# A change to a kernel

A Trainium2 kernel in Tile for eight cores. Each change is traced through the code before it is run; then its result is given, and at the end why.

## The inputs

From the reference program:

~~~python
kernel_name = 'mk_decoder_preln_d1_seqx_r4_3567b8'
~~~

The reference program's inputs, by name, type and shape, before any split over the cores:

~~~text
x: bfloat16 [64, 256, 256]
ctx_1024: bfloat16 [64, 120, 256]
L0_attn_W: bfloat16 [768, 256]
L0_attn_b: bfloat16 [768]
L0_xattn_Wq: bfloat16 [256, 256]
L0_xattn_Wkv: bfloat16 [32, 256]
L0_xattn_Wc: bfloat16 [256, 256]
L0_ffn_W_router: bfloat16 [256, 4]
L0_ffn_W1: bfloat16 [4, 256, 1024]
L0_ffn_b1: bfloat16 [4, 1024]
L0_ffn_Wo: bfloat16 [1024, 256]
L0_ffn_bo: bfloat16 [256]
L0_ffn_ln_gamma: bfloat16 [256]
L0_ffn_ln_beta: bfloat16 [256]
~~~

## The kernel

This version passes the check below. Parts that the changes do not touch are left out, as marked.

~~~python
from concourse import bass, mybir
from concourse.masks import make_identity
from concourse.kernels.custom_comms.mesh import tile_mesh_allgather_device
BF = mybir.dt.bfloat16
F32 = mybir.dt.float32
ALU = mybir.AluOpType
ACTF = mybir.ActivationFunctionType
AX = mybir.AxisListType
GROUPS = [list(range(8))]
NB = 8
M = 120
SCALE = 0.25
NEG = -1.0e30
EARLY = 2
LIMIT_SELF = 3600.0 / 540
LIMIT_CROSS = 3600.0 * 16 / 270
def input_shard_spec():
    return {}
class Consts:
    pass
def load_consts(tc, nc, ins, cp, wp):
    c = Consts()
    c.ident = cp.tile([128, 128], BF, name="ident")
    make_identity(nc, c.ident[:])
    c.w_raw = wp.tile([128, 6, 256], BF, name="w_raw")
    nc.scalar.dma_start(out=c.w_raw[:], in_=ins["L0_attn_W"][:, :].rearrange("(i p) c -> p i c", p=128))
    brow = wp.tile([1, 512], BF, name="brow")
# ... lines 28 to 30 left out
    c.wq_raw = wp.tile([128, 2, 256], BF, name="wq_raw")
    nc.scalar.dma_start(out=c.wq_raw[:], in_=ins["L0_xattn_Wq"][:, :].rearrange("(i p) c -> p i c", p=128))
    c.wkv_raw = wp.tile([32, 256], BF, name="wkv_raw")
    nc.scalar.dma_start(out=c.wkv_raw[:], in_=ins["L0_xattn_Wkv"][:, :])
    c.wc_raw = wp.tile([128, 2, 256], BF, name="wc_raw")
    nc.scalar.dma_start(out=c.wc_raw[:], in_=ins["L0_xattn_Wc"][:, :].rearrange("(i p) c -> p i c", p=128))
    c.wr = cp.tile([128, 2, 4], BF, name="wr")
    c.rows = wp.tile([1, 2, 256], BF, name="rows")
    c.bo = cp.tile([128, 256], BF, name="bo")
    nc.gpsimd.memset(c.bo[:], 0.0)
    c.w1 = cp.tile([128, 4, 2, 1024], BF, name="w1")
    c.wo = cp.tile([128, 8, 256], BF, name="wo")
    c.b1 = cp.tile([128, 1024], BF, name="b1")
    nc.gpsimd.memset(c.b1[:], 0.0)
    c.ohT = [cp.tile([128, 256], BF, name=f"ohT{i}") for i in range(NB)]
    for i in range(NB):
        nc.gpsimd.memset(c.ohT[i][:], 0.0)
    c.sel = cp.tile([128, 4, 128], BF, name="sel")
    c.ones = cp.tile([128, 256], BF, name="ones")
    nc.vector.memset(c.ones[:], 1.0)
    c.kz = [cp.tile([128, 2, 8, 256], BF, name=f"kz{i}") for i in range(3)]
    nc.vector.memset(c.kz[0][:], 0.0)
    c.prio = cp.tile([128, 2, 4], F32, name="prio")
    for e in range(4):
        nc.gpsimd.memset(c.prio[:, :, e:e + 1], float(4 - e))
    c.mhalf = cp.tile([128, 2], F32, name="mhalf")
    nc.gpsimd.memset(c.mhalf[:], -0.5)
    c.eps = cp.tile([128, 2], F32, name="eps")
    nc.gpsimd.memset(c.eps[:, 0:1], 1e-5)
    nc.gpsimd.memset(c.eps[:, 1:2], 0.0)
    c.wkeo = cp.tile([128, 2, 2, 4, 32], BF, name="wkeo")
    nc.gpsimd.memset(c.wkeo[:], 0.0)
    return c
def load_late(nc, ins, c):
    nc.sync.dma_start(out=c.wr[:], in_=ins["L0_ffn_W_router"][:, :].rearrange("(k p) e -> p k e", p=128))
    nc.sync.dma_start(out=c.rows[:, 0, :], in_=ins["L0_ffn_ln_gamma"][:].unsqueeze(0))
    nc.sync.dma_start(out=c.rows[:, 1, :], in_=ins["L0_ffn_ln_beta"][:].unsqueeze(0))
    nc.sync.dma_start(out=c.bo[0:1, :], in_=ins["L0_ffn_bo"][:].unsqueeze(0))
    nc.sync.dma_start(out=c.b1[0:4, :], in_=ins["L0_ffn_b1"][:, :])
def load_w1(nc, ins, c, e):
    nc.sync.dma_start(out=c.w1[:, e, :, :], in_=ins["L0_ffn_W1"][e, :, :].rearrange("(k p) i -> p k i", p=128))
    if e == 3:
        nc.sync.dma_start(out=c.wo[:], in_=ins["L0_ffn_Wo"][:, :].rearrange("(i p) o -> p i o", p=128))
def transposed_weight(nc, ps, c, dst, src, lo, hi, act=False):
    for i in range(lo, hi):
        pt = ps.tile([128, 2, 128], BF, tag="mm", name="wt_ps")
        for k in range(2):
            nc.tensor.transpose(pt[:, k, :], src[:, i, k * 128:(k + 1) * 128], c.ident[:])
        if act and i % 2:
            nc.scalar.copy(out=dst[:, :, i * 128:(i + 1) * 128], in_=pt[:])
        else:
            nc.vector.tensor_copy(out=dst[:, :, i * 128:(i + 1) * 128], in_=pt[:])
def prep_biases(nc, cp, ps, c):
    c.wT = cp.tile([128, 2, 768], BF, name="wT")
    c.bqv = cp.tile([128, 2], F32, name="bqv")
    pt = ps.tile([128, 2, 1], F32, tag="mm", name="bq_ps")
    for i in range(2):
        nc.tensor.matmul(pt[:, i, :], lhsT=c.brow[:, i * 128:(i + 1) * 128], rhs=c.ones[0:1, 0:1], start=True, stop=True)
    nc.vector.tensor_copy(out=c.bqv[:], in_=pt[:, :, 0])
    c.bvb = cp.tile([128, 2, 256], F32, name="bvb")
    pb = ps.tile([128, 2, 256], F32, tag="mm", name="bv_ps")
    for j in range(2):
        nc.tensor.matmul(pb[:, j, :], lhsT=c.ones[0:1, 0:128], rhs=c.brow[:, 256:512], start=True, stop=True)
    nc.vector.tensor_copy(out=c.bvb[:], in_=pb[:])
def prep_xattn_weights(nc, cp, ps, c):
    c.wqT = cp.tile([128, 2, 256], BF, name="wqT")
    transposed_weight(nc, ps, c, c.wqT, c.wq_raw, 0, 2)
    c.wcT = cp.tile([128, 2, 256], BF, name="wcT")
    transposed_weight(nc, ps, c, c.wcT, c.wc_raw, 0, 2)
    c.wkvT = cp.tile([128, 2, 32], BF, name="wkvT")
    pt = ps.tile([128, 2, 32], BF, tag="mm", name="wkvt_ps")
# ... lines 102 to 108 left out
def prep_late(nc, cp, ps, c):
    for e in range(4):
        nc.gpsimd.tensor_copy(out=c.sel[:, e, :], in_=c.ident[:, e:e + 1].to_broadcast([128, 128]))
    c.gb = cp.tile([128, 2, 256], F32, name="gb")
    gps = ps.tile([128, 2, 256], F32, tag="mm", name="gb_ps")
    nc.tensor.matmul(gps[:], lhsT=c.ones[0:1, 0:128], rhs=c.rows[:], start=True, stop=True)
    nc.vector.tensor_copy(out=c.gb[:], in_=gps[:])
def ln_stats(nc, wk, x, tag):
    st = wk.tile([128, 2, 6], F32, tag=tag + "st", name="ln_st")
    mv = wk.tile([128, 2, 2], F32, tag=tag + "mv", name="ln_mv")
    for j in range(2):
        nc.vector.bn_stats(out=st[:, j, :], in_=x[:, j, :])
        nc.vector.bn_aggr(out=mv[:, j, :], in_=st[:, j, :])
    return mv
def rstd_act(nc, wk, c, mv, tag, ret=False):
    r = wk.tile([128, 2], F32, tag=tag + "rs", name="rs")
    nc.scalar.activation(out=r[:], in_=mv[:, :, 1], func=ACTF.Ln, bias=c.eps[:, 0:1])
    last = nc.scalar.activation(out=r[:], in_=r[:], func=ACTF.Exp, scale=-0.5)
    return (r, last) if ret else r
def rstd_pool(nc, wk, c, mv, eps, tag):
    r = wk.tile([128, 2], F32, tag=tag + "rs", name="rs")
    nc.vector.tensor_scalar(out=r[:], in0=mv[:, :, 1], scalar1=eps, scalar2=None, op0=ALU.add)
    nc.gpsimd.tensor_tensor(out=r[:], in0=r[:], in1=c.mhalf[:], op=ALU.pow)
    return r
def ln_apply(eng, x, mv, r, out):
    for j in range(2):
        eng.tensor_scalar(out=out[:, j, :], in0=x[:, j, :], scalar1=mv[:, j, 0:1], scalar2=r[:, j:j + 1],
                          op0=ALU.subtract, op1=ALU.mult)
def transpose_tokens(nc, wk, ps, c, src, tag, bufs=None):
    pt = ps.tile([128, 2, 256], BF, tag="mm", name="tt_ps")
    for j in range(2):
        for k in range(2):
            nc.tensor.transpose(pt[:, k, j * 128:(j + 1) * 128], src[:, j, k * 128:(k + 1) * 128], c.ident[:])
    dst = wk.tile([128, 2, 256], BF, tag=tag, name=tag, bufs=bufs)
    nc.vector.tensor_copy(out=dst[:], in_=pt[:])
    return dst
def normalize_half(nc, wk, pv, out):
    r = wk.tile([128, 2, 8, 1], F32, tag="nh_r", name="nh_r")
    nc.vector.reciprocal(out=r[:], in_=pv[:, :, :, 16:17])
    nc.vector.tensor_tensor(out=out.rearrange("p j (h d) -> p j h d", h=8), in0=pv[:, :, :, 0:16],
                            in1=r[:].to_broadcast([128, 2, 8, 16]), op=ALU.mult)
class Phase1:
    def __init__(self, nc, wk, pst, ps, c, xin, cin, x1, x2, st):
        self.nc, self.wk, self.pst, self.ps, self.c = nc, wk, pst, ps, c
        self.xin, self.cin, self.x1, self.x2, self.st = xin, cin, x1, x2, st
        self.d = [{} for _ in range(NB)]
        self.steps = []
    def at(self, slot, prio, fn, *a):
        self.steps.append((slot, prio, len(self.steps), fn, a))
    def plan(self):
        for b in range(NB):
            t = 12 * b
            if b > 0:
                offs = (1, 2, 3, 4, 5, 6, 8) if b == 1 else (t - 20, t - 19, t - 15, t - 13, t - 12, t - 10, t - 9)
                fns = (self.p_stats, self.p_rstd, self.p_apply, self.p_trans, self.p_q, self.p_k, self.p_v)
                for o, fn in zip(offs, fns):
                    self.at(o, 5, fn, b)
            for m in range(2):
                for i in range(4):
                    s0 = t + 6 * m + i
                    self.at(s0 - 1, 0, self.a_s, b, m, i)
                    self.at(s0, 1, self.a_exp, b, m, i)
                    self.at(s0 + 2, 2, self.a_pv, b, m, i)
                self.at(t + 6 * m + 6, 3, self.a_norm, b, m)
            u = t + 12
            self.at(t + 7, 6, self.ctx_kvt, b)
            self.at(t + 10, 6, self.ctx_mk, b)
            self.at(u + 1, 4, self.b_stats, b)
            self.at(u + 2, 4, self.b_rstd, b)
            self.at(u + 3, 4, self.b_apply, b)
            self.at(u + 4, 4, self.b_trans, b)
            self.at(u + 5, 4, self.b_q, b)
            self.at(u + 6, 4, self.b_pick, b)
            self.at(u + 9, 3, self.b_count, b)
            for m in range(2):
                for i in range(2):
                    s0 = u + 10 + 6 * m + i
                    self.at(s0 - 1, 0, self.l_s, b, m, i)
                    self.at(s0, 1, self.l_exp, b, m, i)
                    self.at(s0 + 1, 2, self.l_pv, b, m, i)
                self.at(u + 10 + 6 * m + 3, 3, self.l_norm, b, m)
            w = u + 20
            self.at(w, 4, self.o_trans, b)
            self.at(w + 1, 4, self.o_proj, b)
            self.at(w + 2, 4, self.r_stats, b)
            self.at(w + 3, 4, self.r_rstd, b)
            self.at(w + 4, 4, self.r_apply, b)
            self.at(w + 5, 4, self.r_trans, b)
            self.at(w + 7, 7, self.r_logits, b)
            self.at(w + 9, 7, self.r_onehot, b)
    def run(self):
        for _, _, _, fn, a in sorted(self.steps, key=lambda e: e[:3]):
            fn(*a)
    def p_stats(self, b):
        self.d[b]["mv"] = ln_stats(self.nc, self.wk, self.xin[b], "a")
    def p_rstd(self, b):
        self.d[b]["r"] = rstd_act(self.nc, self.wk, self.c, self.d[b]["mv"], "a")
    def p_apply(self, b):
        d = self.d[b]
        d["xn"] = self.wk.tile([128, 2, 256], BF, tag="xna", name="xna", bufs=2)
        ln_apply(self.nc.vector, self.xin[b], d["mv"], d["r"], d["xn"])
    def p_trans(self, b):
        d = self.d[b]
        d["xnT"] = transpose_tokens(self.nc, self.wk, self.ps, self.c, d["xn"], "xnTa", 2)
    def p_q(self, b):
        self.p_qk(b, 0)
    def p_k(self, b):
        self.p_qk(b, 1)
    def p_qk(self, b, which):
        nc, c, d = self.nc, self.c, self.d[b]
        xnT = d["xnT"]
        pq = self.ps.tile([128, 2, 256], F32, tag="mm", name="pq")
        for m in range(2):
            for k in range(2):
# ... lines 223 to 225 left out
        if which == 0:
            d["q"] = self.wk.tile([128, 2, 256], BF, tag="qT", name="qT")
            nc.vector.tensor_tensor(out=d["q"][:], in0=pq[:], in1=c.bqv[:].unsqueeze(2).to_broadcast([128, 2, 256]),
                                    op=ALU.add)
        else:
            kz = d["kz"] = c.kz[b % 3]
            kT = self.wk.tile([128, 2, 256], BF, tag="kT", name="kT", bufs=2)
            nc.vector.tensor_copy(out=kT[:], in_=pq[:])
            for h in range(8):
                eng = nc.scalar if b == 0 and h % 2 else nc.sync
                eng.dma_start(out=kz[16 * h:16 * h + 16, :, h, :], in_=kT[16 * h:16 * h + 16, :, :])
    def p_v(self, b):
        nc, c, d = self.nc, self.c, self.d[b]
        xnT = d["xnT"]
        v = d["v"] = self.wk.tile([128, 2, 16, 17], BF, tag="v", name="v")
        nc.gpsimd.memset(v[:, :, :, 16:17], 1.0)
        pvv = self.ps.tile([128, 2, 256], F32, tag="mm", name="pvv")
        for s in range(2):
            for k in range(2):
                nc.tensor.matmul(pvv[:, s, :], lhsT=xnT[:, k, s * 128:(s + 1) * 128], rhs=c.wT[:, k, 512:768],
                                 start=(k == 0), stop=(k == 1))
        nc.vector.tensor_tensor(out=v[:, :, :, 0:16], in0=pvv[:].rearrange("p s (h d) -> p s h d", h=16),
                                in1=c.bvb[:].rearrange("p s (h d) -> p s h d", h=16), op=ALU.add)
    def a_s(self, b, m, i):
        nc, d = self.nc, self.d[b]
        kz, q = d["kz"], d["q"]
        sp = d["sp", m, i] = self.ps.tile([128, 2, 512], F32, tag="S", name="sp")
        for e in range(2):
            h = i * 2 + e
            nc.tensor.matmul(sp[:, e, 128:384], lhsT=kz[:, m, h, 0:128], rhs=q[:, m, 0:256], start=True, stop=True)
            nc.tensor.matmul(sp[:, e, 0:128], lhsT=kz[:, m, h, 128:256], rhs=q[:, m, 128:256], start=True, stop=True)
    def a_exp(self, b, m, i):
        nc, d = self.nc, self.d[b]
        sp = d.pop(("sp", m, i))
        pT = d["pT", m, i] = self.wk.tile([128, 2, 3, 128], BF, tag="pT", name="pT", bufs=5)
        nc.scalar.activation(out=pT[:].rearrange("p h b t -> p h (b t)"), in_=sp[:, :, 0:384], func=ACTF.Exp,
                             scale=SCALE)
        nc.gpsimd.affine_select(out=pT[:, :, 0:2, :], in_=pT[:, :, 0:2, :], pattern=[[0, 2], [0, 2], [1, 128]],
                                compare_op=ALU.is_ge, fill=0.0, base=0, channel_multiplier=-1)
    def a_pv(self, b, m, i):
        nc, d = self.nc, self.d[b]
        if i == 0:
            d["pva"] = self.ps.tile([128, 2, 8, 17], F32, tag="pv", name="pva")
        pv, v = d["pva"], d["v"]
        pT = d.pop(("pT", m, i))
        for gi in range(2):
            hl = i * 2 + gi
            h = m * 8 + hl
            nc.tensor.matmul(pv[:, 0, hl, :], lhsT=pT[:, gi, 1, :], rhs=v[:, 0, h, :], start=True, stop=True)
            nc.tensor.matmul(pv[:, 1, hl, :], lhsT=pT[:, gi, 2, :], rhs=v[:, 0, h, :], start=True, stop=False)
            nc.tensor.matmul(pv[:, 1, hl, :], lhsT=pT[:, gi, 0, :], rhs=v[:, 1, h, :], start=False, stop=True)
    def a_norm(self, b, m):
        nc, d = self.nc, self.d[b]
        at = self.wk.tile([128, 2, 128], F32, tag="at", name="at", bufs=2)
        normalize_half(nc, self.wk, d["pva"], at[:])
        if m == 0:
            self.x1[b] = self.wk.tile([128, 2, 256], F32, tag="x1", name="x1", bufs=4)
        cs = slice(m * 128, m * 128 + 128)
        nc.gpsimd.tensor_tensor(out=self.x1[b][:, :, cs], in0=at[:], in1=self.xin[b][:, :, cs], op=ALU.add)
    def ctx_kvt(self, b):
        nc, c, d, ctx = self.nc, self.c, self.d[b], self.cin[:, b, :]
        pt = self.ps.tile([128, 2, M], BF, tag="mm", name="ct_ps")
        for k in range(2):
            nc.tensor.transpose(pt[:, k, :], ctx[:, k * 128:(k + 1) * 128], c.ident[0:M, 0:M])
        d["kvT"] = self.wk.tile([128, 2, M], BF, tag="kvT", name="kvT")
        nc.vector.tensor_copy(out=d["kvT"][:], in_=pt[:])
    def ctx_mk(self, b):
        nc, c, d = self.nc, self.c, self.d[b]
        kvT = d["kvT"]
        mk = d["mk"] = self.wk.tile([128, 2, M], BF, tag="mk", name="mk")
        pm = self.ps.tile([128, 2 * M + 16], F32, tag="mm", name="mk_ps")
        for eo in range(2):
            for k in range(2):
                nc.tensor.matmul(pm[:, eo * M:(eo + 1) * M], lhsT=c.wkeo[:, k, eo, :, :].rearrange("p g d -> p (g d)"),
                                 rhs=kvT[:, k, :], start=(k == 0), stop=(k == 1))
        for k in range(2):
            nc.tensor.matmul(pm[0:M, 2 * M:2 * M + 16], lhsT=kvT[:, k, :], rhs=c.wkvT[:, k, 16:32], start=(k == 0),
                             stop=(k == 1))
        nc.vector.tensor_copy(out=mk[:], in_=pm[:, 0:2 * M].rearrange("p (e m) -> p e m", e=2))
        nc.gpsimd.tensor_tensor(out=self.bound.sq[:, b, :], in0=mk[0:16, 0, :], in1=mk[0:16, 0, :], op=ALU.mult)
        d["vx"] = self.wk.tile([M, 17], F32, tag="vx", name="vx")
        nc.gpsimd.memset(d["vx"][:, 16:17], 1.0)
        nc.vector.tensor_copy(out=d["vx"][:, 0:16], in_=pm[0:M, 2 * M:2 * M + 16])
    def b_stats(self, b):
        self.d[b]["mv"] = ln_stats(self.nc, self.wk, self.x1[b], "b")
    def b_rstd(self, b):
        self.d[b]["r"] = rstd_act(self.nc, self.wk, self.c, self.d[b]["mv"], "b")
    def b_apply(self, b):
        d = self.d[b]
        d["xn"] = self.wk.tile([128, 2, 256], BF, tag="xnb", name="xnb", bufs=2)
        ln_apply(self.nc.vector, self.x1[b], d["mv"], d["r"], d["xn"])
    def b_trans(self, b):
        d = self.d[b]
        d["xnT"] = transpose_tokens(self.nc, self.wk, self.ps, self.c, d["xn"], "xnTb")
    def b_q(self, b):
        nc, c, d = self.nc, self.c, self.d[b]
        xnT = d["xnT"]
        pq = self.ps.tile([128, 2, 256], F32, tag="mm", name="pq2")
        for m in range(2):
            for k in range(2):
                nc.tensor.matmul(pq[:, m, :], lhsT=c.wqT[:, k, m * 128:(m + 1) * 128], rhs=xnT[:, k, :],
                                 start=(k == 0), stop=(k == 1))
        d["qT"] = self.wk.tile([128, 2, 256], BF, tag="qT2", name="qT2")
        nc.scalar.copy(out=d["qT"][:], in_=pq[:])
    def b_pick(self, b):
        nc, wk, d = self.nc, self.wk, self.d[b]
        qT, kvT = d["qT"], d["kvT"]
        sc = self.ps.tile([128, 2, M], F32, tag="mm", name="sc")
# ... lines 334 to 337 left out
        mx = wk.tile([128, 2, 1], F32, tag="xmx", name="xmx")
        nc.vector.reduce_max(out=mx[:], in_=sc[:], axis=AX.X)
        oh = d["oh"] = wk.tile([128, 2, M], BF, tag="xoh", name="xoh")
        nc.vector.tensor_tensor(out=oh[:], in0=sc[:], in1=mx[:].to_broadcast([128, 2, M]), op=ALU.is_equal)
        nm = wk.tile([128, 2, 1], F32, tag="xnm", name="xnm")
        nc.vector.reduce_sum(out=nm[:], in_=oh[:], axis=AX.X)
        nrb = d["nrb"] = wk.tile([128, 2, 1], BF, tag="xnrb", name="xnrb")
        with nc.allow_low_precision(reason="1/ties is a reciprocal of a small integer"):
            nc.vector.reciprocal(out=nrb[:], in_=nm[:])
    def b_count(self, b):
        nc, d = self.nc, self.d[b]
        cn = self.ps.tile([M, 1], F32, tag="mm", name="cn")
        for j in range(2):
            nc.tensor.matmul(cn[:], lhsT=d["oh"][:, j, :], rhs=d["nrb"][:, j, :], start=(j == 0), stop=(j == 1))
        d["vc"] = self.wk.tile([M, 17], BF, tag="vc", name="vc")
        nc.vector.tensor_scalar(out=d["vc"][:], in0=d["vx"][:], scalar1=cn[:], scalar2=None, op0=ALU.mult)
    def l_s(self, b, m, i):
        nc, d = self.nc, self.d[b]
        sp = d["lp", m, i] = self.ps.tile([M, 2, 2, 256], F32, tag="S", name="lp")
        for eo in range(2):
            for gi in range(2):
                rows = slice(32 * (i * 2 + gi), 32 * (i * 2 + gi) + 32)
                nc.tensor.matmul(sp[:, gi, eo, :], lhsT=d["mk"][rows, eo, :], rhs=d["qT"][rows, m, :], start=True,
                                 stop=True)
    def l_exp(self, b, m, i):
        nc, d = self.nc, self.d[b]
        sp = d.pop(("lp", m, i))
        pT = d["pX", m, i] = self.wk.tile([M, 4, 256], BF, tag="pX", name="pX")
        self.last = nc.scalar.activation(out=pT[:].rearrange("p h t -> p (h t)"), in_=sp[:].rearrange("p a b t -> p (a b t)"),
                             func=ACTF.Exp, scale=SCALE)
    def l_pv(self, b, m, i):
        nc, d = self.nc, self.d[b]
        if i == 0:
            d["pvb"] = self.ps.tile([128, 2, 8, 17], F32, tag="pv", name="pvb")
        pT = d.pop(("pX", m, i))
        for hh in range(4):
            for j in range(2):
                nc.tensor.matmul(d["pvb"][:, j, i * 4 + hh, :], lhsT=pT[:, hh, j * 128:(j + 1) * 128], rhs=d["vc"][:],
                                 start=True, stop=True)
    def l_norm(self, b, m):
        d = self.d[b]
        if m == 0:
            d["ao"] = self.wk.tile([128, 2, 256], BF, tag="ao", name="ao", bufs=2)
        normalize_half(self.nc, self.wk, d["pvb"], d["ao"][:, :, m * 128:m * 128 + 128])
    def o_trans(self, b):
        d = self.d[b]
        d["aoT"] = transpose_tokens(self.nc, self.wk, self.ps, self.c, d["ao"], "aoT", 2)
    def o_proj(self, b):
        nc, c, d = self.nc, self.c, self.d[b]
        py = self.ps.tile([128, 2, 256], F32, tag="mm", name="py")
        for j in range(2):
            for k in range(2):
                nc.tensor.matmul(py[:, j, :], lhsT=d["aoT"][:, k, j * 128:(j + 1) * 128], rhs=c.wcT[:, k, :],
                                 start=(k == 0), stop=(k == 1))
        self.x2[b] = self.wk.tile([128, 2, 256], F32, tag="x2", name="x2", bufs=2)
        nc.vector.tensor_tensor(out=self.x2[b][:], in0=py[:], in1=self.x1[b][:], op=ALU.add)
    def r_stats(self, b):
        self.d[b]["mv"] = ln_stats(self.nc, self.wk, self.x2[b], "c")
    def r_rstd(self, b):
        self.d[b]["r"] = rstd_pool(self.nc, self.wk, self.c, self.d[b]["mv"], 1e-5, "c")
    def r_apply(self, b):
        d = self.d[b]
        d["xn3"] = self.wk.tile([128, 2, 256], BF, tag="xn3", name="xn3", bufs=NB)
        ln_apply(self.nc.vector, self.x2[b], d["mv"], d["r"], d["xn3"])
        d["y"] = self.wk.tile([128, 2, 256], F32, tag="y", name="y", bufs=NB)
        self.nc.gpsimd.tensor_tensor(out=d["y"][:], in0=self.x2[b][:],
                                     in1=self.c.gb[:, 1:2, :].to_broadcast([128, 2, 256]), op=ALU.add)
    def r_trans(self, b):
        d = self.d[b]
        d["xnT3"] = transpose_tokens(self.nc, self.wk, self.ps, self.c, d["xn3"], "xnTc", NB)
    def r_logits(self, b):
        nc, wk, ps, c, d = self.nc, self.wk, self.ps, self.c, self.d[b]
        xn, xnT = d["xn3"], d["xnT3"]
        lg = ps.tile([128, 2, 4], F32, tag="mm", name="lg")
        for j in range(2):
            for k in range(2):
                nc.tensor.matmul(lg[:, j, :], lhsT=xnT[:, k, j * 128:(j + 1) * 128], rhs=c.wr[:, k, :],
                                 start=(k == 0), stop=(k == 1))
        mx = wk.tile([128, 2, 1], F32, tag="rmx", name="rmx")
        nc.vector.reduce_max(out=mx[:], in_=lg[:], axis=AX.X)
        eq = wk.tile([128, 2, 4], F32, tag="req", name="req")
        nc.vector.tensor_tensor(out=eq[:], in0=lg[:], in1=mx[:].to_broadcast([128, 2, 4]), op=ALU.is_equal)
        nc.vector.tensor_tensor(out=eq[:], in0=eq[:], in1=c.prio[:], op=ALU.mult)
        nc.vector.reduce_max(out=mx[:], in_=eq[:], axis=AX.X)
        oh = d["roh"] = wk.tile([128, 2, 4], BF, tag="roh", name="roh")
        nc.vector.tensor_tensor(out=oh[:], in0=eq[:], in1=mx[:].to_broadcast([128, 2, 4]), op=ALU.is_equal)
    def r_onehot(self, b):
        nc, c, d = self.nc, self.c, self.d[b]
        pt = self.ps.tile([4, 256], BF, tag="mm", name="oht_ps")
        for j in range(2):
            nc.tensor.transpose(pt[:, j * 128:(j + 1) * 128], d["roh"][:, j, :], c.ident[:])
        nc.vector.tensor_copy(out=c.ohT[b][0:4, :], in_=pt[:])
        self.st[b].extend([d["xn3"], d["xnT3"], d["y"]])
class Phase2:
    def __init__(self, tc, nc, wk, ps, c, st, last, send):
        self.tc, self.nc, self.wk, self.ps, self.c, self.st, self.last, self.send = tc, nc, wk, ps, c, st, last, send
        self.d = [{} for _ in range(NB)]
    def prep(self, b):
        nc, c, wk, d = self.nc, self.c, self.wk, self.d[b]
        xnT, ohT = self.st[b][1], c.ohT[b]
        mb = wk.tile([128, 4, 256], BF, tag="mb", name="mb", bufs=2)
        for e2 in range(2):
            pm = self.ps.tile([128, 2, 256], F32, tag="mm", name="mb_ps")
            for e in range(2):
                nc.tensor.matmul(pm[:, e, :], lhsT=c.sel[:, e2 * 2 + e, :], rhs=ohT[:], start=True, stop=True)
            nc.vector.tensor_copy(out=mb[:, e2 * 2:e2 * 2 + 2, :], in_=pm[:])
        xm = d["xm"] = wk.tile([128, 2, 4, 256], BF, tag="xm", name="xm", bufs=2)
        for k in range(2):
            eng = nc.gpsimd if k == 0 else nc.vector
            eng.tensor_tensor(out=xm[:, k, :, :], in0=mb[:],
                              in1=xnT[:, k, :].unsqueeze(1).to_broadcast([128, 4, 256]), op=ALU.mult)
    def hidden(self, b, half):
        nc, c, d = self.nc, self.c, self.d[b]
        if half == 0:
            d["hp"] = self.wk.tile([128, 8, 256], BF, tag="hp", name="hp", bufs=3)
        hp, ohT = d["hp"], c.ohT[b]
        ph = self.ps.tile([128, 4, 256], F32, tag="S", name="ph")
        for ii in range(4):
            self.chunk(d, ohT, ph, ii, half * 4 + ii)
        with self.tc.issue_after(self.last().ins):
            for q in range(2):
                i = half * 4 + q * 2
                nc.scalar.activation(out=hp[:, i:i + 2, :], in_=ph[:, q * 2:q * 2 + 2, :], func=ACTF.Gelu)
    def quarter(self, b, q):
        nc, c, d = self.nc, self.c, self.d[b]
        if q == 0:
            d["hp"] = self.wk.tile([128, 8, 256], BF, tag="hp", name="hp", bufs=3)
        if q % 2 == 0:
            self.ph = self.ps.tile([128, 4, 256], F32, tag="S", name="ph")
        for ii in range(q % 2 * 2, q % 2 * 2 + 2):
            self.chunk(d, c.ohT[b], self.ph, ii, q // 2 * 4 + ii)
        if q % 2:
            nc.scalar.copy(out=d["hp"][:, q * 2 - 2:q * 2 + 2, :], in_=self.ph[:])
    def chunk(self, d, ohT, ph, ii, i):
        nc, c, xm = self.nc, self.c, d["xm"]
        for k in (1, 0):
            for e in range(4):
                nc.tensor.matmul(ph[:, ii, :], lhsT=c.w1[:, e, k, i * 128:(i + 1) * 128], rhs=xm[:, k, e, :],
                                 start=(e == 0 and k == 1), stop=False)
        nc.tensor.matmul(ph[:, ii, :], lhsT=c.b1[:, i * 128:(i + 1) * 128], rhs=ohT[:], start=False, stop=True)
    def gelu(self, b):
        hp = self.d[b]["hp"]
        with self.tc.issue_after(self.last().ins):
            for h in range(2):
                s = hp[:, h * 4:h * 4 + 4, :]
                self.nc.scalar.activation(out=s, in_=s, func=ACTF.Gelu)
    def out(self, b):
        nc, c, wk, hp = self.nc, self.c, self.wk, self.d[b]["hp"]
        xn, y = self.st[b][0], self.st[b][2]
        py = self.ps.tile([128, 2, 256], F32, tag="pv", name="fy")
        for j in range(2):
            for i in range(8):
                nc.tensor.matmul(py[:, j, :], lhsT=hp[:, i, j * 128:(j + 1) * 128], rhs=c.wo[:, i, :],
                                 start=(i == 0), stop=False)
            nc.tensor.matmul(py[:, j, :], lhsT=c.ones[:, 0:128], rhs=c.bo[:], start=False, stop=False)
            nc.tensor.matmul(py[:, j, :], lhsT=c.ident[:], rhs=xn[:, j, :], start=False, stop=True)
        mv = ln_stats(nc, wk, py, "d")
        r = rstd_pool(nc, wk, c, mv, 1e-12, "d")
        z = wk.tile([128, 2, 256], F32, tag="z", name="z", bufs=2)
        ln_apply(nc.vector, py, mv, r, z)
        nc.vector.tensor_tensor(out=z[:], in0=z[:], in1=c.gb[:, 0:1, :].to_broadcast([128, 2, 256]), op=ALU.mult)
        xo = wk.tile([128, 2, 256], BF, tag="xo", name="xo", bufs=2)
        nc.vector.tensor_tensor(out=xo[:], in0=z[:], in1=y[:], op=ALU.add)
        self.send(b, xo)
def slow_layer_norm(nc, wk, c, x, out, eps, tag):
    st = wk.tile([128, 2, 6], F32, tag="ln_st", name="ln_st")
    mv = wk.tile([128, 2, 2], F32, tag="ln_mv", name="ln_mv")
    for j in range(2):
        nc.vector.bn_stats(out=st[:, j, :], in_=x[:, j, :])
        nc.vector.bn_aggr(out=mv[:, j, :], in_=st[:, j, :])
    rs = wk.tile([128, 2], F32, tag="ln_rs", name="ln_rs")
    nc.gpsimd.tensor_scalar(out=rs[:], in0=mv[:, :, 1], scalar1=eps, scalar2=None, op0=ALU.add)
    nc.gpsimd.tensor_tensor(out=rs[:], in0=rs[:], in1=c.mhalf[:], op=ALU.pow)
    for j in range(2):
        nc.vector.tensor_scalar(out=out[:, j, :], in0=x[:, j, :], scalar1=mv[:, j, 0:1], scalar2=rs[:, j:j + 1],
                                op0=ALU.subtract, op1=ALU.mult)
def slow_normalize_heads(nc, wk, pv, out):
    r = wk.tile([128, 16, 1], F32, tag="nh_r", name="nh_r")
    nc.vector.reciprocal(out=r[:], in_=pv[:, :, 16:17])
    nc.vector.tensor_tensor(out=out.rearrange("p (h d) -> p h d", h=16), in0=pv[:, :, 0:16],
                            in1=r[:].to_broadcast([128, 16, 16]), op=ALU.mult)
def slow_softmax_rows(nc, wk, ps, c, s_ps, n, tag):
    mx = wk.tile([128, 1], F32, tag="sm_mx", name="sm_mx")
    nc.vector.reduce_max(out=mx[:], in_=s_ps[:, 0:n], axis=AX.X)
    nb = wk.tile([128, 1], F32, tag="sm_nb", name="sm_nb")
    nc.vector.tensor_scalar(out=nb[:], in0=mx[:], scalar1=-SCALE, scalar2=None, op0=ALU.mult)
    p = wk.tile([128, 256], BF, tag="sm_p", name="sm_p")
    nc.scalar.activation(out=p[:, 0:n], in_=s_ps[:, 0:n], func=ACTF.Exp, bias=nb[:], scale=SCALE)
    return p
def slow_self_attn(nc, wk, ps, c, x, x1):
    xn = wk.tile([128, 2, 256], BF, tag="xn", name="xn")
    slow_layer_norm(nc, wk, c, x, xn, 1e-5, "a")
    xnT = transpose_tokens(nc, wk, ps, c, xn, "xnT")
    qT = wk.tile([128, 2, 256], BF, tag="qT", name="qT")
    kE = wk.tile([128, 2, 256], BF, tag="kE", name="kE")
    kO = wk.tile([128, 2, 256], BF, tag="kO", name="kO")
    for which in range(2):
        pq = ps.tile([128, 2, 256], F32, tag="mm", name="pq")
# ... lines 536 to 540 left out
        if which == 0:
            nc.vector.tensor_tensor(out=qT[:], in0=pq[:], in1=c.bqv[:].unsqueeze(2).to_broadcast([128, 2, 256]),
                                    op=ALU.add)
        else:
            nc.vector.tensor_scalar(out=kE[:], in0=pq[:], scalar1=c.me[:], scalar2=None, op0=ALU.mult)
            nc.vector.tensor_scalar(out=kO[:], in0=pq[:], scalar1=c.mo[:], scalar2=None, op0=ALU.mult)
    v = wk.tile([128, 2, 16, 17], BF, tag="v", name="v")
    nc.gpsimd.memset(v[:, :, :, 16:17], 1.0)
    pvv = ps.tile([128, 2, 256], F32, tag="mm", name="pvv")
# ... lines 550 to 555 left out
    pv = [ps.tile([128, 16, 17], F32, tag="pv", name=f"pv{j}") for j in range(2)]
    for hp in range(8):
        m, g = hp // 4, hp % 4
        rows = slice(32 * g, 32 * g + 32)
        pT = wk.tile([128, 2, 3, 128], BF, tag="pT", name="pT")
        for eo in range(2):
            kk = kE if eo == 0 else kO
            for j in range(2):
                n = 128 * (j + 1)
                sp = ps.tile([128, 512], F32, tag="S", name="spt")
                nc.tensor.matmul(sp[:, 0:n], lhsT=qT[rows, m, j * 128:(j + 1) * 128], rhs=kk[rows, m, 0:n],
                                 start=True, stop=True)
                nc.vector.tensor_tensor(out=sp[:, n - 128:n], in0=sp[:, n - 128:n], in1=c.triadd[:], op=ALU.add)
                p = slow_softmax_rows(nc, wk, ps, c, sp, n, "a")
                pt = ps.tile([128, 2, 128], BF, tag="mm", name="pt_ps")
                for s in range(j + 1):
                    nc.tensor.transpose(pt[:, s, :], p[:, s * 128:(s + 1) * 128], c.ident[:])
                if j == 0:
                    nc.vector.tensor_copy(out=pT[:, eo, 1, :], in_=pt[:, 0, :])
                else:
                    nc.vector.tensor_copy(out=pT[:, eo, 2, :], in_=pt[:, 0, :])
                    nc.vector.tensor_copy(out=pT[:, eo, 0, :], in_=pt[:, 1, :])
        for eo in range(2):
            h = hp * 2 + eo
            nc.tensor.matmul(pv[0][:, h, :], lhsT=pT[:, eo, 1, :], rhs=v[:, 0, h, :], start=True, stop=True)
            nc.tensor.matmul(pv[1][:, h, :], lhsT=pT[:, eo, 2, :], rhs=v[:, 0, h, :], start=True, stop=False)
            nc.tensor.matmul(pv[1][:, h, :], lhsT=pT[:, eo, 0, :], rhs=v[:, 1, h, :], start=False, stop=True)
    for j in range(2):
        at = wk.tile([128, 256], F32, tag="at", name="at")
        slow_normalize_heads(nc, wk, pv[j], at[:])
        nc.gpsimd.tensor_tensor(out=x1[:, j, :], in0=at[:], in1=x[:, j, :], op=ALU.add)
def slow_ctx_prep(nc, wk, ps, c, ctx):
    pt = ps.tile([128, 2, M], BF, tag="mm", name="ct_ps")
    for k in range(2):
        nc.tensor.transpose(pt[:, k, :], ctx[:, k * 128:(k + 1) * 128], c.ident[0:M, 0:M])
    kvT = wk.tile([128, 2, M], BF, tag="kvT", name="kvT")
    nc.vector.tensor_copy(out=kvT[:], in_=pt[:])
    mk = wk.tile([128, 2, M], BF, tag="mk", name="mk")
    pm = ps.tile([128, 2, M], F32, tag="mm", name="mk_ps")
    for eo in range(2):
        for k in range(2):
            nc.tensor.matmul(pm[:, eo, :], lhsT=c.wkeo[:, k, eo, :, :].rearrange("p g d -> p (g d)"), rhs=kvT[:, k, :],
                             start=(k == 0), stop=(k == 1))
    nc.vector.tensor_copy(out=mk[:], in_=pm[:])
    vx = wk.tile([M, 17], F32, tag="vx", name="vx")
    nc.gpsimd.memset(vx[:, 16:17], 1.0)
    pm2 = ps.tile([M, 16], F32, tag="mm", name="mv_ps")
# ... lines 603 to 606 left out
def slow_cross_attn(nc, wk, ps, c, x1, x2, prep):
    kvT, mk, vx = prep
    xn = wk.tile([128, 2, 256], BF, tag="xn", name="xn2")
    slow_layer_norm(nc, wk, c, x1, xn, 1e-5, "b")
    xnT = transpose_tokens(nc, wk, ps, c, xn, "xnT")
    pq = ps.tile([128, 2, 256], F32, tag="mm", name="pq2")
# ... lines 613 to 616 left out
    qT = wk.tile([128, 2, 256], BF, tag="qT2", name="qT2")
    nc.vector.tensor_copy(out=qT[:], in_=pq[:])
    sc = ps.tile([128, 2, M], F32, tag="mm", name="sc")
# ... lines 620 to 623 left out
    mx = wk.tile([128, 2, 1], F32, tag="xmx", name="xmx")
    nc.vector.reduce_max(out=mx[:], in_=sc[:], axis=AX.X)
    oh = wk.tile([128, 2, M], BF, tag="xoh", name="xoh")
    nc.vector.tensor_tensor(out=oh[:], in0=sc[:], in1=mx[:].to_broadcast([128, 2, M]), op=ALU.is_equal)
    nm = wk.tile([128, 2, 1], F32, tag="xnm", name="xnm")
    nc.vector.reduce_sum(out=nm[:], in_=oh[:], axis=AX.X)
    nr = wk.tile([128, 2, 1], F32, tag="xnr", name="xnr")
    nc.vector.reciprocal(out=nr[:], in_=nm[:])
    nrb = wk.tile([128, 2, 1], BF, tag="xnrb", name="xnrb")
    nc.vector.tensor_copy(out=nrb[:], in_=nr[:])
    cn = ps.tile([M, 1], F32, tag="mm", name="cn")
    for j in range(2):
        nc.tensor.matmul(cn[:], lhsT=oh[:, j, :], rhs=nrb[:, j, :], start=(j == 0), stop=(j == 1))
    vc = wk.tile([M, 17], BF, tag="vc", name="vc")
    nc.vector.tensor_scalar(out=vc[:], in0=vx[:], scalar1=cn[:], scalar2=None, op0=ALU.mult)
    cr = ps.tile([1, M], F32, tag="mm", name="cr")
    for j in range(2):
        nc.tensor.matmul(cr[:], lhsT=nrb[:, j, :], rhs=oh[:, j, :], start=(j == 0), stop=(j == 1))
    pen = wk.tile([1, M], BF, tag="pen", name="pen")
    nc.vector.tensor_scalar(out=pen[:], in0=cr[:], scalar1=0.0, scalar2=NEG, op0=ALU.is_equal, op1=ALU.mult)
    pp = ps.tile([128, M], F32, tag="mm", name="pen_ps")
    nc.tensor.matmul(pp[:], lhsT=c.ones[0:1, 0:128], rhs=pen[:], start=True, stop=True)
    penb = wk.tile([128, M], F32, tag="penb", name="penb")
    nc.vector.tensor_copy(out=penb[:], in_=pp[:])
    pv = [ps.tile([128, 16, 17], F32, tag="pv", name=f"xpv{j}") for j in range(2)]
    for hq in range(4):
        m = hq // 2
        pT = wk.tile([M, 4, 256], BF, tag="pX", name="pX")
        for hh in range(4):
            g = (hq % 2) * 2 + hh // 2
            rows = slice(32 * g, 32 * g + 32)
            for j in range(2):
                sp = ps.tile([128, 512], F32, tag="S", name="lpt")
                nc.tensor.matmul(sp[:, 0:M], lhsT=qT[rows, m, j * 128:(j + 1) * 128], rhs=mk[rows, hh % 2, :],
                                 start=True, stop=True)
                nc.vector.tensor_tensor(out=sp[:, 0:M], in0=sp[:, 0:M], in1=penb[:], op=ALU.add)
                p = slow_softmax_rows(nc, wk, ps, c, sp, M, "x")
                pt = ps.tile([M, 128], BF, tag="mm", name="px_ps")
                nc.tensor.transpose(pt[:], p[:, 0:M], c.ident[:])
                nc.vector.tensor_copy(out=pT[:, hh, j * 128:(j + 1) * 128], in_=pt[:])
        for hh in range(4):
            for j in range(2):
                nc.tensor.matmul(pv[j][:, hq * 4 + hh, :], lhsT=pT[:, hh, j * 128:(j + 1) * 128], rhs=vc[:],
                                 start=True, stop=True)
    ao = wk.tile([128, 2, 256], BF, tag="ao", name="ao", bufs=2)
    for j in range(2):
        slow_normalize_heads(nc, wk, pv[j], ao[:, j, :])
    aoT = transpose_tokens(nc, wk, ps, c, ao, "aoT")
    py = ps.tile([128, 2, 256], F32, tag="mm", name="py")
# ... lines 673 to 677 left out
def slow_ffn_dense(nc, wk, ps, c, x2, xo):
    xn = wk.tile([128, 2, 256], BF, tag="xn3", name="xn3")
    slow_layer_norm(nc, wk, c, x2, xn, 1e-5, "c")
    xnT = transpose_tokens(nc, wk, ps, c, xn, "xnT")
    lg = ps.tile([128, 2, 4], F32, tag="mm", name="lg")
# ... lines 683 to 686 left out
    mx = wk.tile([128, 2, 1], F32, tag="rmx", name="rmx")
    nc.vector.reduce_max(out=mx[:], in_=lg[:], axis=AX.X)
    eq = wk.tile([128, 2, 4], F32, tag="req", name="req")
# ... lines 690 to 692 left out
    oh = wk.tile([128, 2, 4], F32, tag="roh", name="roh")
    nc.vector.tensor_tensor(out=oh[:], in0=eq[:], in1=mx[:].to_broadcast([128, 2, 4]), op=ALU.is_equal)
    ohb = wk.tile([128, 2, 4], BF, tag="rohb", name="rohb")
    nc.vector.tensor_copy(out=ohb[:], in_=oh[:])
    pt = ps.tile([4, 256], BF, tag="mm", name="oht_ps")
    for j in range(2):
        nc.tensor.transpose(pt[:, j * 128:(j + 1) * 128], ohb[:, j, :], c.ident[:])
    ohT = wk.tile([4, 256], BF, tag="ohT", name="ohT")
    nc.vector.tensor_copy(out=ohT[:], in_=pt[:])
    xmT = wk.tile([128, 4, 2, 256], BF, tag="xmT", name="xmT")
    for j in range(2):
        xm = wk.tile([128, 4, 256], BF, tag="xm", name="xm")
# ... lines 705 to 707 left out
        pt = ps.tile([128, 8, 128], BF, tag="mm", name="xm_ps")
# ... lines 709 to 713 left out
    hT = wk.tile([128, 8, 256], BF, tag="hT", name="hT")
    for i2 in range(4):
        ph = ps.tile([128, 2, 256], F32, tag="S", name="ph")
        for ii in range(2):
            i = i2 * 2 + ii
            for e in range(4):
                for k in range(2):
                    nc.tensor.matmul(ph[:, ii, :], lhsT=c.w1[:, e, k, i * 128:(i + 1) * 128], rhs=xmT[:, e, k, :],
                                     start=(e == 0 and k == 0), stop=False)
            nc.tensor.matmul(ph[:, ii, :], lhsT=c.b1[0:4, i * 128:(i + 1) * 128], rhs=ohT[:], start=False, stop=True)
        nc.scalar.activation(out=hT[:, i2 * 2:i2 * 2 + 2, :], in_=ph[:], func=ACTF.Gelu)
    py = ps.tile([128, 2, 256], F32, tag="mm", name="fy")
    for j in range(2):
        for i in range(8):
            nc.tensor.matmul(py[:, j, :], lhsT=hT[:, i, j * 128:(j + 1) * 128], rhs=c.wo[:, i, :],
                             start=(i == 0), stop=False)
        nc.tensor.matmul(py[:, j, :], lhsT=c.ones[0:1, 0:128], rhs=c.bo[0:1, :], start=False, stop=True)
    y = wk.tile([128, 2, 256], F32, tag="y", name="y")
    nc.vector.tensor_tensor(out=y[:], in0=py[:], in1=xn[:], op=ALU.add)
    z = wk.tile([128, 2, 256], F32, tag="z", name="z")
# ... lines 734 to 739 left out
def slow_path(tc, nc, x, ctx, out, c):
# ... lines 741 to 744 left out
    ):
        pidx = sc.tile([128, 1], mybir.dt.int32, name="pidx")
        nc.gpsimd.iota(pidx[:], pattern=[[0, 1]], base=0, channel_multiplier=1)
        podd = sc.tile([128, 1], mybir.dt.int32, name="podd")
        nc.vector.tensor_single_scalar(podd[:], pidx[:], 16, op=ALU.bitwise_and)
        c.mo = sc.tile([128, 1], F32, name="mo")
        nc.vector.tensor_scalar(out=c.mo[:], in0=podd[:], scalar1=1.0 / 16, scalar2=None, op0=ALU.mult)
        c.me = sc.tile([128, 1], F32, name="me")
        nc.vector.tensor_scalar(out=c.me[:], in0=podd[:], scalar1=-1.0 / 16, scalar2=1.0, op0=ALU.mult, op1=ALU.add)
        c.triadd = sc.tile([128, 128], F32, name="triadd")
# ... lines 755 to 757 left out
        with tc.For_i(0, 64, 1) as i:
            xb = wk.tile([128, 2, 256], BF, name="xb")
            nc.sync.dma_start(out=xb[:], in_=x[bass.ds(i, 1), :, :].rearrange("b (j p) c -> p (b j) c", p=128))
            cb = wk.tile([M, 256], BF, name="cb")
            nc.sync.dma_start(out=cb[:], in_=ctx[bass.ds(i, 1), :, :].rearrange("b m c -> m (b c)"))
            x1 = wk.tile([128, 2, 256], F32, name="sx1")
            x2 = wk.tile([128, 2, 256], F32, name="sx2")
            xo = wk.tile([128, 2, 256], BF, name="sxo")
            prep = slow_ctx_prep(nc, wk, ps, c, cb)
            slow_self_attn(nc, wk, ps, c, xb, x1)
            slow_cross_attn(nc, wk, ps, c, x1, x2, prep)
            slow_ffn_dense(nc, wk, ps, c, x2, xo)
            nc.sync.dma_start(out=out[bass.ds(i, 1), :, :].rearrange("b (j p) c -> p (b j) c", p=128), in_=xo[:])
class Bound:
    def __init__(self, nc, cp, wk, ps, c):
        self.nc, self.cp, self.wk, self.ps, self.c = nc, cp, wk, ps, c
        self.sums = cp.tile([128, 4, 2], F32, name="bsums")
        self.sq = cp.tile([16, NB, M], BF, name="mksq")
        self.k2 = cp.tile([1, 2], F32, name="k2")
        self.bd = cp.tile([128, 128], F32, name="bd")
    def corners(self):
        nc = self.nc
        self.e = e = self.wk.tile([8, 128], BF, tag="be", name="be", bufs=1)
        nc.gpsimd.memset(e[:], 1.0)
        nc.gpsimd.affine_select(out=e[:], in_=e[:], pattern=[[1, 128]], compare_op=ALU.is_ge, fill=0.0, base=0,
                                channel_multiplier=-16)
        nc.gpsimd.affine_select(out=e[:], in_=e[:], pattern=[[-1, 128]], compare_op=ALU.is_ge, fill=0.0, base=15,
                                channel_multiplier=16)
    def blocks(self):
        nc, e = self.nc, self.e
        pb = self.ps.tile([128, 128], F32, tag="mm", name="bd_ps")
        nc.tensor.matmul(pb[:], lhsT=e[:], rhs=e[:], start=True, stop=True)
        nc.vector.tensor_copy(out=self.bd[:], in_=pb[:])
    def gram(self, i):
        nc, c = self.nc, self.c
        w = c.wqT if i == 2 else c.wT
        o = i * 256 if i < 2 else 0
        g = self.ps.tile([128, 2, 128], F32, tag="mm", name="gram")
        for m in range(2):
# ... lines 797 to 799 left out
        t = self.wk.tile([128, 2, 128], F32, tag="bt", name="bt", bufs=1)
        nc.vector.tensor_tensor(out=t[:], in0=g[:], in1=self.bd[:].unsqueeze(1).to_broadcast([128, 2, 128]),
                                op=ALU.mult)
        nc.vector.reduce_sum(out=self.sums[:, i, :], in_=t[:], axis=AX.X, apply_absolute_value=True)
    def keys(self, half):
        nc = self.nc
        p = self.ps.tile([1, 4, M], F32, tag="mm", name="k2_ps")
        nc.tensor.matmul(p[:], lhsT=self.c.ones[0:16, 0:1], rhs=self.sq[:, half * 4:half * 4 + 4, :], start=True,
                         stop=True)
        nc.vector.reduce_max(out=self.k2[:, half:half + 1], in_=p[:].rearrange("p b m -> p (b m)"), axis=AX.X)
    def fold(self):
        nc, wk, c = self.nc, self.wk, self.c
        nc.vector.tensor_copy(out=self.sums[:, 3, :], in_=c.bqv[:])
        r = wk.tile([128, 4, 1], BF, tag="br", name="br", bufs=1)
        nc.vector.reduce_max(out=r[:], in_=self.sums[:], axis=AX.X, apply_absolute_value=True)
        p = self.ps.tile([1, 4, 128], F32, tag="mm", name="br_ps")
        for i in range(4):
            nc.tensor.matmul(p[:, i, :], lhsT=r[:, i, :], rhs=c.ident[:], start=True, stop=True)
        m = self.m = wk.tile([1, 4, 1], F32, tag="bm", name="bm", bufs=1)
        nc.vector.reduce_max(out=m[:], in_=p[:], axis=AX.X)
    def decide(self, flag):
        nc, wk, m = self.nc, self.wk, self.m
        nc.gpsimd.memset(flag[:], 0.0)
        sq, sk, sx, mb = (m[:, i, :] for i in range(4))
        nc.vector.tensor_tensor(out=mb, in0=mb, in1=mb, op=ALU.mult)
        nc.vector.scalar_tensor_tensor(out=mb, in0=sq, scalar=270.0 / 16, in1=mb, op0=ALU.mult, op1=ALU.add)
        nc.vector.tensor_tensor(out=mb, in0=mb, in1=sk, op=ALU.mult)
        k = wk.tile([1, 1], F32, tag="bk", name="bk", bufs=1)
        nc.vector.reduce_max(out=k[:], in_=self.k2[:], axis=AX.X)
        nc.vector.tensor_tensor(out=k[:], in0=k[:], in1=sx, op=ALU.mult)
        nc.vector.tensor_scalar(out=mb, in0=mb, scalar1=LIMIT_SELF, scalar2=None, op0=ALU.is_le)
        nc.vector.tensor_scalar(out=k[:], in0=k[:], scalar1=LIMIT_CROSS, scalar2=None, op0=ALU.is_le)
        nc.vector.tensor_tensor(out=k[:], in0=k[:], in1=mb, op=ALU.mult)
        nc.vector.tensor_scalar(out=flag[0:1, :], in0=k[:].to_broadcast([1, 8]), scalar1=-1.0, scalar2=1.0, op0=ALU.mult,
                                op1=ALU.add)
def kernel(tc, ins, outs):
# ... lines 836 to 838 left out
    with tc.sbuf_pool(name="const", bufs=1) as cp:
        c, flags = fast_path(tc, nc, ins, x, ctx, out, pid, cp)
        top = cp.tile([128, 1], F32, name="top")
        nc.vector.reduce_max(out=top[:], in_=flags[:].rearrange("p r f -> p (r f)"), axis=AX.X)
        topi = cp.tile([128, 1], mybir.dt.int32, name="topi")
# ... lines 844 to 847 left out
def fast_path(tc, nc, ins, x, ctx, out, pid, cp):
# ... lines 849 to 853 left out
    ):
        nc.scalar.preload_act_table_set("natural_log_exp_and_others")
        xin = [cp.tile([128, 2, 256], BF, name=f"xin{b}") for b in range(NB)]
        def load_x(b):
            nc.sync.dma_start(out=xin[b][:], in_=x[bass.ds(pid * NB + b, 1), :, :].rearrange("b (j p) c -> p (b j) c", p=128))
        load_x(0)
        c = load_consts(tc, nc, ins, cp, wp)
        load_x(1)
        cin = cp.tile([M, NB, 256], BF, name="cin")
        nc.sync.dma_start(out=cin[:], in_=ctx[bass.ds(pid * NB, NB), :, :].rearrange("b m c -> m b c"))
        for b in range(2, NB):
            load_x(b)
        load_late(nc, ins, c)
        x1 = [None] * NB
        x2 = [None] * NB
        rr, rh = ([[] for _ in range(NB)] for _ in range(2))
        ph = Phase1(nc, wk, pst, ps, c, xin, cin, x1, x2, rr)
        o = out.rearrange("(r b) (j p) c -> b p r j c", b=NB, p=128)
        def send(b, xo):
            every = c.kz[b % 3][:].rearrange("p m h t -> p (m h t)").rearrange("p (r f) -> p r f", r=8)
            tile_mesh_allgather_device(tc, every, xo[:].rearrange("p j c -> p (j c)"), "R p f -> S p R f",
                                       replica_groups=GROUPS, stream=b % 2)
            for j in range(2):
                nc.sync.dma_start(out=o[b, :, :, j, :], in_=every[:, :, j * 256:(j + 1) * 256])
        ph.bound = bound = Bound(nc, cp, wk, ps, c)
        flag = cp.tile([128, 8], BF, name="flag")
        flags = cp.tile([128, 8, 8], BF, name="flags")
        def check():
            bound.decide(flag)
            tile_mesh_allgather_device(tc, flags[:], flag[:], "R p f -> S p R f", replica_groups=GROUPS, stream=2)
        p2 = Phase2(tc, nc, wk, ps, c, rr, lambda: ph.last, send)
        with tc.manual_schedule(engines={mybir.EngineType.PE, mybir.EngineType.SP}):
            with tc.high_priority():
                ph.p_stats(0)
                ph.p_rstd(0)
                ph.p_apply(0)
                prep_biases(nc, cp, ps, c)
                transposed_weight(nc, ps, c, c.wT, c.w_raw, 0, 4)
                ph.p_trans(0)
                ph.p_qk(0, 1)
                ph.p_qk(0, 0)
                transposed_weight(nc, ps, c, c.wT, c.w_raw, 4, 6)
                ph.p_v(0)
            ph.plan()
            ph.at(-1, 9, nc.gpsimd.memset, c.kz[1][:], 0.0)
            ph.at(4, 9, nc.gpsimd.memset, c.kz[2][:], 0.0)
            ph.at(1, 9, prep_xattn_weights, nc, cp, ps, c)
            ph.at(3, 9, prep_late, nc, cp, ps, c)
            for e in range(4):
                ph.at(8 + 3 * e, 9, load_w1, nc, ins, c, e)
            for b in range(EARLY):
                f = 12 * NB + 12 * b
                ph.at(f - 8 - 4 * b, 8, p2.prep, b)
                for q in range(4):
                    ph.at(f + q, 8, p2.quarter, b, q)
                ph.at(12 * NB + 17, 8, p2.gelu, b)
                ph.at(12 * NB + 19 + b, 8, p2.out, b)
            for b in range(EARLY, NB):
                f = 12 * NB + 18 + 3 * (b - EARLY)
                ph.at(f - 4, 8, p2.prep, b)
                ph.at(f, 8, p2.hidden, b, 0)
                ph.at(f + 1, 8, p2.hidden, b, 1)
                ph.at(f + 4, 8, p2.out, b)
            ph.at(0, 9, bound.corners)
            ph.at(16, 9, bound.blocks)
            for i in range(3):
                ph.at(28 + 12 * i, 9, bound.gram, i)
            g = 12 * NB + 18
            for i in range(2):
                ph.at(g + 2 + i, 9, bound.keys, i)
            ph.at(g + 4, 9, bound.fold)
            ph.at(g + 7, 9, check)
            ph.run()
    return c, flags
~~~

## The check

Each version is built for the chip and then run in the instruction-level simulator with its race detector on. The run must end, and the outputs must be finite and agree with the reference within bounds. A version can fail by a data race, a semaphore race, a deadlock, NaN or inf, wrong values, a read of memory that it has not written, or a refusal by the build. The simulator fills memory that was never written with NaN and refuses most reads of bytes that still belong to an earlier tile. Tile gives a tile its slot at its first write; tiles of one tag take their slots in the order in which the code first writes them, while other ready work may be reordered; a deadlock over slots is found when the kernel is built.

## Change 1, to the kernel above

~~~diff
--- before.py
+++ after.py
@@ -173,21 +173,22 @@
             u = t + 12
             self.at(t + 7, 6, self.ctx_kvt, b)
             self.at(t + 10, 6, self.ctx_mk, b)
-            self.at(u + 1, 4, self.b_stats, b)
-            self.at(u + 2, 4, self.b_rstd, b)
-            self.at(u + 3, 4, self.b_apply, b)
-            self.at(u + 4, 4, self.b_trans, b)
-            self.at(u + 5, 4, self.b_q, b)
-            self.at(u + 6, 4, self.b_pick, b)
-            self.at(u + 9, 3, self.b_count, b)
+            o = (1, 2, 2.5, 3, 4, 5, 6.5) if b == NB - 1 else (1, 2, 3, 4, 5, 6, 9)
+            self.at(u + o[0], 4, self.b_stats, b)
+            self.at(u + o[1], 4, self.b_rstd, b)
+            self.at(u + o[2], 4, self.b_apply, b)
+            self.at(u + o[3], 4, self.b_trans, b)
+            self.at(u + o[4], 4, self.b_q, b)
+            self.at(u + o[5], 4, self.b_pick, b)
+            self.at(u + o[6], 3, self.b_count, b)
+            s1, sm, w = (8, 2, u + 13) if b == NB - 1 else (10, 6, u + 20)
             for m in range(2):
                 for i in range(2):
-                    s0 = u + 10 + 6 * m + i
+                    s0 = u + s1 + sm * m + i
                     self.at(s0 - 1, 0, self.l_s, b, m, i)
                     self.at(s0, 1, self.l_exp, b, m, i)
                     self.at(s0 + 1, 2, self.l_pv, b, m, i)
-                self.at(u + 10 + 6 * m + 3, 3, self.l_norm, b, m)
-            w = u + 20
+                self.at(u + s1 + sm * m + 3, 3, self.l_norm, b, m)
             self.at(w, 4, self.o_trans, b)
             self.at(w + 1, 4, self.o_proj, b)
             self.at(w + 2, 4, self.r_stats, b)
@@ -432,7 +433,7 @@
     def __init__(self, tc, nc, wk, ps, c, st, last, send):
         self.tc, self.nc, self.wk, self.ps, self.c, self.st, self.last, self.send = tc, nc, wk, ps, c, st, last, send
         self.d = [{} for _ in range(NB)]
-    def prep(self, b):
+    def prep(self, b, early=False):
         nc, c, wk, d = self.nc, self.c, self.wk, self.d[b]
         xnT, ohT = self.st[b][1], c.ohT[b]
         mb = wk.tile([128, 4, 256], BF, tag="mb", name="mb", bufs=2)
@@ -440,10 +441,10 @@
             pm = self.ps.tile([128, 2, 256], F32, tag="mm", name="mb_ps")
             for e in range(2):
                 nc.tensor.matmul(pm[:, e, :], lhsT=c.sel[:, e2 * 2 + e, :], rhs=ohT[:], start=True, stop=True)
-            nc.vector.tensor_copy(out=mb[:, e2 * 2:e2 * 2 + 2, :], in_=pm[:])
+            (nc.scalar.copy if early else nc.vector.tensor_copy)(out=mb[:, e2 * 2:e2 * 2 + 2, :], in_=pm[:])
         xm = d["xm"] = wk.tile([128, 2, 4, 256], BF, tag="xm", name="xm", bufs=2)
         for k in range(2):
-            eng = nc.gpsimd if k == 0 else nc.vector
+            eng = nc.gpsimd if k == 0 or early else nc.vector
             eng.tensor_tensor(out=xm[:, k, :, :], in0=mb[:],
                               in1=xnT[:, k, :].unsqueeze(1).to_broadcast([128, 4, 256]), op=ALU.mult)
     def hidden(self, b, half):
@@ -902,14 +903,13 @@
             for e in range(4):
                 ph.at(8 + 3 * e, 9, load_w1, nc, ins, c, e)
             for b in range(EARLY):
-                f = 12 * NB + 12 * b
-                ph.at(f - 8 - 4 * b, 8, p2.prep, b)
-                for q in range(4):
-                    ph.at(f + q, 8, p2.quarter, b, q)
-                ph.at(12 * NB + 17, 8, p2.gelu, b)
-                ph.at(12 * NB + 19 + b, 8, p2.out, b)
+                ph.at(12 * NB - 14 + 4 * b, 8, p2.prep, b, True)
+                for q, s in enumerate(((0, 1, 2, 3), (4.5, 5.5, 8.5, 9.5))[b]):
+                    ph.at(12 * NB + s, 8, p2.quarter, b, q)
+                ph.at(12 * NB + 13, 8, p2.gelu, b)
+                ph.at(12 * NB + 13 + b, 8, p2.out, b)
             for b in range(EARLY, NB):
-                f = 12 * NB + 18 + 3 * (b - EARLY)
+                f = 12 * NB + 12 + 3 * (b - EARLY)
                 ph.at(f - 4, 8, p2.prep, b)
                 ph.at(f, 8, p2.hidden, b, 0)
                 ph.at(f + 1, 8, p2.hidden, b, 1)
@@ -918,7 +918,7 @@
             ph.at(16, 9, bound.blocks)
             for i in range(3):
                 ph.at(28 + 12 * i, 9, bound.gram, i)
-            g = 12 * NB + 18
+            g = 12 * NB + 15
             for i in range(2):
                 ph.at(g + 2 + i, 9, bound.keys, i)
             ph.at(g + 4, 9, bound.fold)
~~~

### Trace

1. The diff, hunk by hunk.
 - `plan`, first part: the offsets of `b_stats` … `b_count` become a tuple `o`, different only for `b == NB - 1`. It touches the `mv`, `r`, `xn`, `xnT`, `qT`, `oh`, `vc` entries of `d`.
 - `plan`, second part: `s1, sm, w = (8, 2, u + 13)` for the last batch and `(10, 6, u + 20)` for the others. It moves `l_s`, `l_exp`, `l_pv`, `l_norm`, `o_trans` onward; PSUM tags `S` and `pv`, SBUF tags `pX` and `ao`.
 - `prep`: with `early`, the `mb` copy moves to ScalarE and both `xm` multiplies run on GpSimd.
 - `fast_path`, EARLY loop: new slots for `prep`, `gelu`, `out` of b = 0, 1 and for `quarter` of b = 1; tags `S`, `pv`, `hp`, `xm`.
 - `fast_path`, second loop: `f` falls from `12 * NB + 18` to `12 * NB + 12`.
 - `fast_path`: `g` falls from 114 to 111.

2. First hunk by numbers. For b = 7, t = 84 and u = 96. The chain is stats 97, rstd 98, apply 98.5, trans 99, q 100, pick 101, count 102.5. `a_norm(7, 1)` is at t + 12 = 96, so `x1[7]` is complete before 97. `b_count` needs `vx` from `ctx_mk` at 94 and `oh` from 101. Is `vc` ready in the code's order before its first reader, `l_pv(7, 0, 0)`? That reader is at 105, so yes. Fractional slots sort as plain numbers in `key=lambda e: e[:3]`. For b = 0..6 the offsets equal the old ones. The lines left out of `b_pick` do not bear on this order.

3. Second hunk, b = 6 first (u = 84, `s1` = 10, `sm` = 6). `l_pv(0, 0)` is at 95, `l_pv(0, 1)` at 96, `l_norm(0)` at 97, `l_pv(1, 0)` at 101, `l_pv(1, 1)` at 102, `l_norm(1)` at 103. The second half's tile appears four slots after the first half has been normalized. That is the same as before.

4. Second hunk, b = 7 (u = 96, `s1` = 8, `sm` = 2). s0 is 104, 105 for m = 0 and 106, 107 for m = 1.
 - `l_s`: 103, 104, 105, 106.
 - `l_exp`: 104, 105, 106, 107.
 - `l_pv`: (0,0) 105, (0,1) 106, (1,0) 107, (1,1) 108.
 - `l_norm`: m = 0 at 96 + 8 + 0 + 3 = 107; m = 1 at 109.
 `l_pv(1, 0)` and `l_norm(0)` share slot 107. Which runs first? `l_pv` has priority 2 and `l_norm` has priority 3, and the sort key is (slot, prio, index). The order at 107 is `l_exp(1, 1)`, then `l_pv(1, 0)`, then `l_norm(0)`.

5. What does that order do to the handle? `l_pv` has `if i == 0:` followed by `d["pvb"] = self.ps.tile([128, 2, 8, 17], F32, tag="pv", name="pvb")`. At 107 it replaces the m = 0 tile under the single key `"pvb"`, which carries no m. It then writes `d["pvb"][:, j, i * 4 + hh, :]` with i = 0, so heads 0..3 of the new tile only. Next `l_norm(0)` calls `normalize_half(self.nc, self.wk, d["pvb"], d["ao"][:, :, m * 128:m * 128 + 128])`, which takes the new tile.

6. Which bytes are read? `nc.vector.reciprocal(out=r[:], in_=pv[:, :, :, 16:17])` covers all eight heads, and the multiply reads `pv[:, :, :, 0:16]` for all eight. Heads 4..7 of the new tile are written only by `l_pv(1, 1)` at slot 108, later in the code. The dependency tracking follows the traced order, so that later write becomes a write after the read; nothing makes the read wait for it. The read of heads 4..7 therefore meets bytes that this tile has never written. The slot held earlier `pva` or `pvb` tiles, so the bytes are an earlier tile's remains, or never written at all. Could the matmuls of heads 0..3 initialize the rest? The Trainium skill's PSUM page says a first matmul clears written-bits over the bank but not the data, and bytes it does not write keep old contents. So they do not.

7. What else follows from the lost handle? The m = 0 tile's heads are never normalized, so columns 0..127 of `ao` for batch 7 would hold m = 1 results in the low half. `l_norm(1)` at 109 reads the complete tile and is right in itself. Even were the read tolerated, batch 7 would be wrong on every core. The losing m = 0 tile has no reader, so its release waits only for its writers; no slot wait hangs on it.

8. `S` slots around 103–107: `lp` at 103, 104, `ph` of `quarter(1, 2)` at 104.5, `lp` at 105, 106. The pool size stands in lines left out. Even with two slots, `ph` takes the first `lp`'s slot after `l_exp` at 104, `lp` at 105 takes the second's after `l_exp` at 105 on ScalarE, and `lp` at 106 takes whichever comes free first: that of the `lp` at 105, after `l_exp` at 106, or `ph`'s, whose last matmuls and copy come at 105.5. PE's fixed order puts the 105.5 matmuls ahead of 106, so no cycle shows.

9. `prep` with `early`: `nc.scalar.copy` reads PSUM `pm` and writes SBUF, legal for ScalarE. GpSimd then reads `mb` and `xnT` in SBUF, never PSUM, so the ban on PSUM there is kept. `prep(0)` at 82 and `prep(1)` at 86 follow `r_onehot(0)` at 41 and `r_onehot(1)` at 53, so `st` and `ohT` exist.

10. Later slots. `quarter(0, ·)` runs at 96..99; `quarter(1, ·)` at 100.5, 101.5, 104.5, 105.5, each pair sharing `self.ph` without another quarter between. `prep(2)` at 104 needs the first `xm`, last read at 99; `prep(3)` at 107 needs the second, last read at 105.5. `hp` has three slots: b = 3 starts at 111, after `out(0)` at 109; b = 4 at 114, after `out(1)` at 110. `prep(7)` is at 119, after `r_onehot(7)` at 109 + 9 = 118.

11. `issue_after(self.last().ins)`: the first Gelu users are `hidden(2, 0)` at 108 and `gelu` at 109, both after the last `l_exp` at 107. `keys` at 113 follows `ctx_mk(7)` at 94. `send(0)` at 109 overwrites `kz[0]`, whose last `a_s` reader is batch 6, finished long before.

12. Weighing: steps 8–11 close without a fault, and no build-time refusal or slot cycle appears in the printed lines. Step 6 is certain, since it comes from the traced order rather than from timing. The reciprocal of batch 7's `l_norm(0)` reads heads 4..7 of a fresh PSUM tile before any instruction of that tile writes them. The wrong values of step 7 come only after it. The forecast is a refused read of unwritten or stale tile bytes.

Verdict before the run: it reads memory that it has not written, or goes out of bounds (chance of passing: 3 in 100).

### Result

The version read memory that it had not written, or went out of bounds.

~~~text
concourse.bass_interp.WorkerFailure: Worker process crashed during simulation: 1 (exit code 1), 2 (exit code 1), 3 (exit code 1), 4 (exit code 1), 5 (exit code 1), 6 (exit code 1), 7 (exit code 1), 8 (exit code 1)
Worker 1 raised RuntimeError: Attempt to read data for psum tensor pvb_3253 (id: 268) accessed memory that's potentially conflicting with
- pvb_3077 (line 372, id: 254)
(The other workers' errors are in this exception's `raised`, and on stderr.)
~~~

## Trying a fix

Steps 4 to 6 found this fault. In the message, `pvb_3253` (id 268) is the tile being read, step 6's fresh one. `pvb_3077` (line 372, id 254) is the earlier `pvb` tile whose bytes remain there. The repair must place `l_norm(0)` before slot 107.

~~~diff
--- before.py
+++ after.py
@@ -189,5 +189,5 @@
                     self.at(s0, 1, self.l_exp, b, m, i)
                     self.at(s0 + 1, 2, self.l_pv, b, m, i)
-                self.at(u + s1 + sm * m + 3, 3, self.l_norm, b, m)
+                self.at(u + s1 + sm * m + 2.5, 3, self.l_norm, b, m)
             self.at(w, 4, self.o_trans, b)
             self.at(w + 1, 4, self.o_proj, b)
~~~

For batch 7, `l_norm(0)` moves to 106.5, between `l_pv(0, 1)` at 106 and `l_pv(1, 0)` at 107, so it reads all eight heads of its own tile. `l_norm(1)` moves to 108.5, after 108 and before `o_trans` at 109. The other batches keep their order around both halves. No tile is added. The remaining risk is a fault later in the compressed tail that the refused read hid; steps 8 to 11 show none. Chance of passing: 88 in 100.

The patched version passed the check.

The run confirms that `l_norm` at + 2.5 lets the whole kernel pass; a chip was not tried. It cures the fault: batch 7's first half is read before `d["pvb"]` is replaced. The change keeps its compressed tail. "must place `l_norm(0)` before slot 107" is too strong: priority 1 at 107 would also put it ahead of `l_pv(1, 0)`, and a key that carries m would keep both tiles reachable in either order. The other batches' norms also move half a slot earlier, which the fault did not require.

## Why change 1 failed

The single handle `d["pvb"]` names whichever tile `l_pv` opened last, so with this one key the first half's `l_norm` has to be traced before the second half's first `l_pv`. The rule comes from the code. Before the change, the halves' 6-slot spacing protected the handle.

A chip would be harmed: columns 0..127 of batch 7's `ao` would come from m = 1 heads and stale PSUM.

The trace in hindsight. Step 4 decided it, with the tie at 107 and the priorities 2 and 3; steps 5 and 6 carried it to heads 4..7 of the new tile. Step 8 supposes at least two `S` slots; the pool size stands in lines left out.

The first result leaves step 7's wrong values unreached, because the refused read ended the run. The patched version's pass settles the doubts of steps 8 to 11 for the simulator, since it leaves the slots weighed there unchanged. Its `l_norm(1)` for batch 7 moves to 108.5, still behind `l_pv(1, 1)` at 108 and ahead of `o_trans` at 109.

To carry over. When a change compresses a slot schedule, recompute the whole order by slot, then priority, then index, and check that no step replaces a dictionary handle before the last step that looks up the previous tile under that key.
